# A change to a kernel

A Trainium2 kernel in raw Bass. Each change is traced through the code before it is run; then its result is given, and at the end why.

## The inputs

From the reference program:

~~~python
kernel_name = 'mk_gnn_preln_d2_gnn_r8_d3d61d'
~~~

The reference program's inputs, by name, type and shape:

~~~text
x: float32 [1250, 1024]
src: int32 [20000]
dst: int32 [20000]
edge_weight: float32 [20000]
L0_gnn_wenc: float32 [500, 1024]
L0_gnn_benc: float32 [500]
L0_gnn_wdec: float32 [1024, 500]
L0_gnn_bdec: float32 [1024]
L0_gnn_conv_weight: float32 [500, 500]
L0_gnn_lin_weight: float32 [500, 500]
L1_gnn_W: float32 [1024, 1024]
L1_gnn_b: float32 [1024]
~~~

## The kernel

This version passes the check below. Parts that the changes do not touch are left out, as marked.

~~~python
from contextlib import ExitStack
import concourse.bass as bass
from concourse import mybir
ALU = mybir.AluOpType
ACT = mybir.ActivationFunctionType
AX = mybir.AxisListType.X
F32 = mybir.dt.float32
F32R = mybir.dt.float32r
F16 = mybir.dt.float16
BF16 = mybir.dt.bfloat16
I32 = mybir.dt.int32
U32 = mybir.dt.uint32
NODES, D, F, EDGES = 1250, 1024, 500, 20000
P = 125
T = NODES // P
KD = D // 128
KF = F // P
W = 25
NW = NODES // W
WC = W * T
WT = P // W
B = 2 * P
NB = NODES // B
BW = B // W
ALIGN = 32
SLOTS = 4
ROW = SLOTS * 128
CH = EDGES // P
RING = 8
# ... lines 30 to 69 stand in the diff
          wenc, benc, wdec, bdec, wconv, wlin, w1, b1, out):
    adj = nc.dram_tensor("adj_scratch", (P, NW, 2 * WC), F32).ap()
    x1d = nc.dram_tensor("x1_scratch", (NODES, D), F32).ap()
    x_t = x.rearrange("(t p) d -> p t d", p=P)
    x1_t = x1d.rearrange("(t p) d -> p t d", p=P)
    out_t = out.rearrange("(t p) d -> p t d", p=P)
    STEPS = schedule()
    banks_of = {}
# ... lines 78 to 88 left out
    with ExitStack() as ctx:
        base = (nc.sbuf_base + 31) // 32 * 32
        def at(name, shape, dt, off):
            assert base + off <= nc.sbuf_usable_end
            return nc.alloc_sbuf_tensor_at(name, shape, dt, offset=base + off)
        def sem(name):
            return ctx.enter_context(nc.semaphore(name))
        top = [0]
        def small(name, shape, dt):
            n = 1
            for s in shape[1:]:
                n *= s
            off = top[0]
            top[0] += (n * (2 if dt in (F16, BF16) else 4) + 31) // 32 * 32
            return at(name, shape, dt, off)
        ident = small("ident", [128, 128], F32)
        lane = small("lane", [128, 128], F32)
        pcol = small("pcol", [128, 1], F32)
        ones = small("ones", [128, 2], F32)
# ... lines 108 to 114 stand in the diff
        nbias = small("nbias", [P, T], F32)
        deg = small("deg", [P, T], F32)
        dsq = small("dsq", [P, T], F32)
        dis = small("dis", [P, T], F32)
        dis_s = small("dis_s", [P, T], F32)
        dis_u = small("dis_u", [P, T], F32)
# ... lines 121 to 129 stand in the diff
        iota250 = small("iota250", [128, WC], F16)
        wbase = small("wbase", [NW, 1], F32)
        cols = small("cols", [128, 4, SLOTS, NW], F32)
        start_f = small("start_f", [NW, 1], F32)
# ... lines 134 to 136 left out
        dacc = small("dacc", [P, WC], F32)
        CST = 20480
        assert top[0] <= CST, top[0]
        R1, R2, R3, R4, R5, R6, R7 = CST, 61440, 93440, 125440, 165440, 181440, 201920
        KEEP = 209920
        h0 = at("h0", [P, T, D], F32, R1)
        we = [at(f"we{i}", [128, KD, F], F32R, R2 + 16000 * i) for i in range(2)]
        h0T = [[at(f"h0T{b}{i}", [128, KD, B], F32R, R3 + 16000 * b + 8000 * i) for i in range(2)] for b in range(2)]
        hT = [at(f"hT{i}", [P, KF, NODES], F32R, R4 + 20000 * i) for i in range(2)]
        wc = [at(f"wc{i}", [P, KF, F], F32R, R5 + 8000 * i) for i in range(2)]
# ... lines 147 to 158 left out
        o_src = [at(f"o_src{i}", [128, RING, 128], F32R, R6 + RING * WC * 4 + RING * 512 * i) for i in range(3)]
# ... lines 160 to 162 left out
        g_ = [at(f"g{i}", [P, T, F], F32R, R1 + 20000 * i) for i in range(2)]
        wl = [at(f"wl{i}", [P, KF, F], F32R, R2 + 8000 * i) for i in range(2)]
        st = [at("st_hi", [P, KF, NODES], F32R, R2 + 16000), at("st_lo", [P, KF, NODES], F32R, R5)]
# ... lines 166 to 199 stand in the diff
        xo_in = [sem(f"xo_in{i}") for i in range(2)]
        stage_out = [sem(f"stage_out{i}") for i in range(STG)]
        x1_out = [sem(f"x1_out{i}") for i in range(2)]
        out_done = [sem(f"out_done{i}") for i in range(2)]
        iotas = sem("iotas")
# ... lines 205 to 217 left out
        lo_ready = sem("lo_ready")
        pair_used = sem("pair_used")
# ... lines 220 to 226 stand in the diff
        bank_free = sem("bank_free")
        cut_hi = sem("cut_hi")
# ... lines 229 to 234 stand in the diff
        unit_ready = sem("unit_ready")
        unit_used = sem("unit_used")
# ... lines 237 to 243 stand in the diff
        bt_ready = sem("bt_ready")
        xo_ready = sem("xo_ready")
        gen_in = sem("gen_in")
        gen_fields = sem("gen_fields")
# ... lines 248 to 251 left out
        gen_deg = sem("gen_deg")
        block = ctx.enter_context(nc.Block())
        def acc_done(eng, g):
            eng.wait_ge(acc_ready, accs[g] + 1)
        def hi_done(eng, g):
            eng.wait_ge(hi_ready, his[g] + 1)
        def read_done(eng, g):
# ... lines 259 to 264 stand in the diff
                acc_done(eng, ("s", n, KF - 1))
            else:
                eng.wait_ge(unit_used, n * (T - 1) + k + 1)
        @block.sync
        def _(sp):
# ... lines 270 to 276 stand in the diff
            sp.dma_start(cut_of["wc"][0][:], wconv.rearrange("(k p) f -> p k f", p=P)).then_inc(cut_in["wc"], 16)
            def load_raw(n):
                if n >= 2:
# ... lines 280 to 289 stand in the diff
                    w = s[1]
                    sp.wait_ge(stage_ready, w + 1)
                    sp.dma_start(adj[:, w, :], stage[:, w % STG, :]).then_inc(stage_out[w % STG], 16)
                elif s[0] == "general":
# ... lines 294 to 297 left out
                    with sp.If(m != 0):
                        acc_done(sp, ("e", NB - 1, KF - 1))
                        for i, a in enumerate((nat_src, nat_dst)):
# ... lines 301 to 309 stand in the diff
                    if s[1] + 1 < NB:
# ... lines 311 to 335 stand in the diff
                        for i in range(2):
                            sp.wait_ge(x1_out[i], 16 * (T // 2))
                        sp.wait_ge(h1_ready, T)
# ... lines 339 to 349 left out
        def _(pool):
# ... lines 351 to 366 left out
            for s in STEPS:
# ... lines 368 to 373 left out
                elif s[0] == "general":
                    pool.wait_ge(missed_ready, 1)
                    m = pool.value_load(missed[0:1, 0:1], min_val=0, max_val=1)
                    with pool.If(m != 0):
# ... lines 378 to 383 left out
                        pool.wait_ge(gen_deg, NW + 1)
                    pool.wait_ge(deg_sum, NW)
                    nc.gpsimd.tensor_copy(ones[:, 1:2], ones[:, 0:1]).then_inc(deg_ready, 1)
                elif s[0] == "p":
# ... lines 388 to 398 stand in the diff
                    pool.wait_ge(xo_in[t % 2], 16 * (t // 2 + 1))
                    pool.wait_ge(bt_ready, t + 1)
                    nc.gpsimd.tensor_tensor(xo[:, t % 2, :], xo[:, t % 2, :], bt[:], ALU.add).then_inc(xo_ready, 1)
        @block.scalar
        def _(act):
# ... lines 404 to 420 stand in the diff
                elif s[0] == "t":
                    b, q = s[1:]
                    if b >= 2:
                        acc_done(act, ("e", b - 2, KF - 1))
# ... lines 425 to 427 left out
                elif s[0] == "e":
# ... lines 429 to 438 left out
                    nc.scalar.activation(hT[0][:, f, B * b:B * (b + 1)], ps, ACT.Sigmoid,
                                         bias=benc_c[:, f:f + 1]).then_inc(hi_ready, 1)
                elif s[0] == "g":
                    t = s[1]
                    acc_done(act, s)
# ... lines 444 to 456 stand in the diff
                        act.wait_ge(deg_sum, w - STG + 1)
                    nc.scalar.copy(stage[:, w % STG, :], wbank[w % 2][0:P, 0:2 * WC]).then_inc(stage_ready, 1)
                elif s[0] == "general":
                    act.wait_ge(missed_ready, 1)
                    m = act.value_load(missed[0:1, 0:1], min_val=0, max_val=1)
                    with act.If(m != 0):
                        act.wait_ge(stage_out[0], 16 * len(range(0, NW, STG)))
                        act.wait_ge(deg_sum, NW)
                        with act.Fori(0, NW) as w:
                            act.wait_ge(gen_used, CH * w + CH + 1)
                            act.wait_ge(gen_deg, w + 1)
                            nc.scalar.copy(stage[:, 0, :], wbank[0][0:P, 0:2 * WC]).then_inc(gen_stage, 1)
# ... lines 469 to 474 stand in the diff
                    act.wait_ge(raw_in[n % 2], 16 * (n // 2 + 1))
# ... lines 476 to 479 left out
                    nc.scalar.copy(units[0][:, u % UNITS, :],
                                   raw[:, n % 2, :, :, k].rearrange("p w d -> p (w d)")).then_inc(unit_hi, 1)
                elif s[0] == "s":
                    n = s[1]
                    for f in range(KF):
# ... lines 485 to 501 stand in the diff
                elif s[0] == "c":
                    k, q = s[1:]
                    c0, c1 = 4 * P * q, min(4 * P * (q + 1), NODES)
                    acc_done(act, s)
                    nc.scalar.copy(a2[0][:, k, c0:c1], bank[banks_of[s]][0:P, 0:c1 - c0]).then_inc(hi_ready, 1)
# ... lines 507 to 513 stand in the diff
                    if t >= 1:
                        act.wait_ge(xo_ready, t)
                    nc.scalar.activation(bt[:], b1_bc[:], ACT.Copy, scale=cb[:, t:t + 1]).then_inc(bt_ready, 1)
        @block.vector
        def _(dve):
            chain = [0]
            v = nc.vector
            def link(ins):
                chain[0] += 1
                ins.then_inc(vec, 1)
                dve.wait_ge(vec, chain[0])
# ... lines 525 to 538 stand in the diff
                    link(v.tensor_tensor(r, r, dis_s[:, t:t + 1], ALU.mult))
                v.scalar_tensor_tensor(m, mv[:, t, 0:1], -1.0, r, ALU.mult, ALU.mult).then_inc(rstd_ready, 1)
            dve.wait_ge(iotas, 9)
# ... lines 542 to 553 left out
            v.tensor_copy(hist[:], bank[0][0:NW // 10, 0:10]).then_inc(hist_copied, 1)
            dve.wait_ge(starts_acc, 1)
            link(v.tensor_scalar(start_f[:], bank[1][0:NW, 0:1], 1.0 / ALIGN, -(ALIGN - 1) / (2.0 * ALIGN), ALU.mult, ALU.add))
# ... lines 557 to 565 stand in the diff
                    v.tensor_tensor(parts[1][:, s[2], :], raw_w[:, s[2], :], parts[0][:, s[2], :].bitcast(F32),
                                    ALU.subtract).then_inc(cut_ready, 1)
                elif s[0] == "edges":
# ... lines 569 to 585 left out
                    for h in range(2):
                        ins = v.tensor_copy(cols[:, 2 * h:2 * h + 2, :, :].rearrange("p a b c -> p (a b c)"),
                                            bank[2 + h][:, 0:2 * SLOTS * NW])
                    ins.then_inc(cols_ready, 1)
# ... lines 590 to 596 stand in the diff
                        r = p % RING
                        if p >= RING:
# ... lines 599 to 605 stand in the diff
                    b, q = s[1:]
# ... lines 607 to 619 left out
                elif s[0] == "general":
                    dve.wait_ge(missed_ready, 1)
                    m = dve.value_load(missed[0:1, 0:1], min_val=0, max_val=1)
                    with dve.If(m != 0):
# ... lines 624 to 639 left out
                        with dve.Fori(0, NW) as w:
                            with dve.Fori(0, CH) as c:
# ... lines 642 to 644 left out
                                v.tensor_scalar(o_src[1][0:P, 0, :], iota128[0:P, :], at_c(slo), at_c(whi), ALU.is_equal, ALU.mult)
                                v.tensor_scalar(o_src[2][0:P, 0, :], iota128[0:P, :], at_c(slo), at_c(wlo), ALU.is_equal, ALU.mult)
                                v.tensor_scalar(o_key[0:P, 0, :], iota250[0:P, :], at_c(key), None,
# ... lines 648 to 654 stand in the diff
                    u = n * T + k
                    dve.wait_ge(unit_hi, u + 1)
                    v.tensor_tensor(units[1][:, u % UNITS, :], raw[:, n % 2, :, :, k].rearrange("p w d -> p (w d)"),
                                    units[0][:, u % UNITS, :].bitcast(F32), ALU.subtract).then_inc(unit_ready, 1)
                elif s[0] == "s":
                    n = s[1]
                    for f in range(KF):
                        g = ("s", n, f)
# ... lines 663 to 709 stand in the diff
                    v.tensor_reduce(csum[:], pc, AX, ALU.add).then_inc(bank_free, 1)
                    read_done(dve, s)
                    v.tensor_tensor(cb[:], csum[:], dis_u[:], ALU.mult).then_inc(cb_ready, 1)
# ... lines 713 to 719 stand in the diff
                    dve.wait_ge(xo_ready, t + 1)
# ... lines 721 to 727 left out
        def _(pe):
# ... lines 729 to 732 left out
            def product(o, lhs, rhs, first, last):
                pe.matmul(o, lhs[0], rhs[0], start=first, stop=False, skip_group_check=True)
                pe.matmul(o, lhs[0], rhs[1], start=False, stop=False, skip_group_check=True)
                return pe.matmul(o, lhs[1], rhs[0], start=False, stop=last, skip_group_check=True)
# ... lines 737 to 744 left out
            for s in STEPS:
# ... lines 746 to 755 left out
                elif s[0] == "win":
# ... lines 757 to 760 left out
                    for j in range(SLOTS):
# ... lines 762 to 771 stand in the diff
                elif s[0] == "t":
                    b, q = s[1:]
                    o = take(s)
                    pe.wait_ge(relu_ready, 2 * b + 2)
                    for i in range(2):
                        for j in range(2):
                            k, t = 2 * q + i, 2 * b + j
                            ins = pe.transpose(o[:, B * i + P * j:B * i + P * (j + 1)], h0[:, t, 128 * k:128 * (k + 1)],
                                               ident[0:P, 0:P])
                    ins.then_inc(acc_ready, 1)
# ... lines 782 to 799 stand in the diff
                elif s[0] == "general":
# ... lines 801 to 816 left out
                elif s[0] == "s":
                    n = s[1]
# ... lines 819 to 826 stand in the diff
                    for k in range(T):
                        u = n * T + k
                        pe.wait_ge(unit_ready, u + 1)
                        for f in range(KF):
                            ins = product(o[f], [g_[i][:, k, P * f:P * (f + 1)] for i in range(2)],
# ... lines 832 to 834 left out
                        if k < T - 1:
                            ins.then_inc(unit_used, 1)
                elif s[0] == "p":
                    t = s[1]
                    for i in range(2):
# ... lines 840 to 847 stand in the diff
                elif s[0] == "c":
                    k, q = s[1:]
                    o = take(s)
                    pe.wait_ge(diag_ready, k + 1)
# ... lines 852 to 862 stand in the diff
                    o = take(s)
                    pe.wait_ge(dis_ready, 1)
                    for t in range(T):
                        def add(part, k, first, last):
                            return pe.matmul(o[0:P, 2 * t:2 * t + 2], a2[part][:, k, P * t:P * (t + 1)], dis16[:, k, :],
                                             start=first, stop=last, skip_group_check=True)
                        for k in range(T - 1):
                            add(0, k, k == 0, False)
                        with pe.If(large != 0):
                            for k in range(T):
                                add(1, k, False, False)
                        ins = add(0, T - 1, False, True)
                    ins.then_inc(acc_ready, 1)
                elif s[0] == "z":
                    b, f = s[1:]
                    o = take(s)[:, 0:B]
                    pe.wait_ge(h1_ready, T)
                    def add(part, k, first, last):
                        for i in range(2):
                            ins = pe.matmul(o, h1[i][:, k, 128 * f:128 * (f + 1)], a2[part][:, k, B * b:B * (b + 1)],
# ... lines 883 to 889 left out
                    add(0, T - 1, False, True).then_inc(acc_ready, 1)
                elif s[0] == "o":
                    t = s[1]
                    for i in range(2):
# ... lines 894 to 903 stand in the diff
    import numpy as np
# ... lines 905 to 927 left out
~~~

## The check

Each version is built for the chip and then run in the instruction-level simulator with its race detector on. The run must end, and the outputs must be finite and agree with the reference within bounds. A version can fail by a data race, a semaphore race, a deadlock, NaN or inf, wrong values, a read of memory that it has not written, or a refusal by the build. The simulator fills memory that was never written with NaN and refuses most reads of bytes that still belong to an earlier tile.

## Change 1, to the kernel above

~~~diff
--- before.py
+++ after.py
@@ -30,40 +30,68 @@
 UNITS = 13
 STG = 4
 XBANKS = 6
+AFTER = 3
+LATE = 3
+ZRING = 9
 HSCALE = 1024.0
 MAGIC = 12582912.0
 EPS = 1e-5
 KEY, SLO, WHI, WLO = range(4)
 def schedule():
-    steps = [("norm", t) for t in range(T)]
-    steps += [("cut", "we", k) for k in range(KD)]
-    steps += [("edges",)]
-    windows = [("win", w) for w in range(NW)]
-    dense = []
-    for b in range(NB):
+    def norms(b):
+        return [("stats", 2 * b), ("stats", 2 * b + 1), ("norm", 2 * b), ("norm", 2 * b + 1)]
+    steps = norms(0) + [("edges",), ("hot", 0)]
+    dense = [("t", 0, q) for q in range(KD // 2)] + norms(1)
+    for b in range(1, NB):
         dense += [("t", b, q) for q in range(KD // 2)]
-        if b:
-            dense += [("e", b - 1, f) for f in range(KF)]
+        if b == 1:
+            dense += norms(2) + [("cut", "we", k) for k in range(KD)] + norms(3) + norms(4)
+        dense += [("e", b - 1, f) for f in range(KF)]
     dense += [("e", NB - 1, f) for f in range(KF)]
+    dense += [("load", "wl")]
     dense += [("cut", "wc", k) for k in range(KF)]
-    dense += [("g", t) for t in range(T)]
-    per = len(dense) / len(windows)
-    for i, w in enumerate(windows):
-        steps += [w] + dense[int(i * per):int((i + 1) * per)]
+    dense += [("g", t) for t in range(T - AFTER)]
+    cost = {"stats": 1.2, "norm": 0.4, "cut": 0.6, "t": 0.8, "e": 2.5, "g": 3.0, "load": 0.0}
+    total, spent, w = sum(cost[s[0]] for s in dense), 0.0, 0
+    for s in dense + [("end",)]:
+        while w < NW and (w * total <= spent * NW or s[0] == "end"):
+            steps += [("hot", w + 1)] * (w + 1 < NW) + [("win", w)]
+            w += 1
+        if s[0] != "end":
+            steps += [s]
+            spent += cost[s[0]]
     steps += [("general",)]
-    steps += [("cut", "wl", k) for k in range(KF)]
+    steps += [("raw", 0)]
+    for i in range(AFTER):
+        steps += [("cut", "wl", k) for k in range(KF) if k % AFTER == i]
+        steps += [("g", T - AFTER + i)]
     for n in range(NB):
-        steps += [("raw", n)] + [("unit", n, k) for k in range(T)] + [("s", n)]
+        if n:
+            steps += [("raw", n)]
+        steps += [("unit", n, k) for k in range(T)] + [("s", n)]
+        if n == 0:
+            steps += [("degrees",)]
+    steps += [("counts", 0)]
     steps += [("cut", "wd", k) for k in range(KF)]
+    steps += [("c", 0, q) for q in range(3)]
     for t in range(T):
-        steps += [("p", t), ("norm1", t)]
-    for k in range(T):
-        steps += [("counts", k)]
-        steps += [("c", k, q) for q in range(3)]
-    steps += [("cut", "w1", k) for k in range(KD)]
+        steps += [("p", t), ("stats1", t)]
+        counts = [("counts", t + 1)] + [("c", t + 1, q) for q in range(3)] if t + 1 < T - LATE else []
+        steps += counts[:2] + [("norm1", t)] + counts[2:]
+        steps += [("h1lo", t)]
+    steps += [("load", "w1")]
+    for t in range(T - LATE, T):
+        steps += [("counts", t)] + [("c", t, q) for q in range(3)]
     steps += [("flag",), ("bias",)]
     for b in range(NB):
-        steps += [("z", b, k) for k in range(KD)]
+        for k in range(1 if b else 0, KD):
+            if b == 0 and k >= KD // 2:
+                steps += [("cut", "w1", k - KD // 2)]
+            steps += [("z", b, k)]
+        if b == 0:
+            steps += [("cut", "w1", k) for k in range(KD // 2, KD)]
+        if b + 1 < NB:
+            steps += [("z", b + 1, 0)]
         steps += [("o", 2 * b + j) for j in range(2)]
     return steps
 def build(nc, x, rows_src, rows_dst, rows_w, nat_src, nat_dst, nat_w,
@@ -108,7 +136,7 @@
         bd_bc = small("bd_bc", [P, D], F32)
         b1_bc = small("b1_bc", [P, D], F32)
         benc_c = small("benc_c", [P, KF], F32)
-        stats = small("stats", [P, 2, 6], F32)
+        stats = small("stats", [P, 2, 2, 6], F32)
         mv = small("mv", [P, T, 2], F32)
         std = small("std", [P, T], F32)
         rstd = small("rstd", [P, T], F32)
@@ -121,9 +149,7 @@
         dis16 = small("dis16", [P, T, 2], F16)
         csum = small("csum", [P, T], F32)
         cb = small("cb", [P, T], F32)
-        lomax = small("lomax", [P, 3 * T], F32)
-        lomax1 = small("lomax1", [P, 1], F32)
-        flagf = small("flagf", [1, 1], F32)
+        degmax = small("degmax", [P, 1], F32)
         flag = small("flag", [1, 1], I32)
         epsc = small("epsc", [P, 1], F32)
         iota128 = small("iota128", [128, 128], F16)
@@ -166,34 +192,33 @@
         oU = R2 + 16000 + 20000
         units = [at(f"unit{i}", [P, UNITS, B], F32R, oU + (UNITS * B * 4 + 31) // 32 * 32 * i) for i in range(2)]
         raw = at("raw", [P, 2, BW, W, T], F32, R5 + 20000)
-        wd_raw = at("wd_raw", [P, KF, D], F32, R1 + 40320)
-        wd = [at(f"wd{i}", [P, KF, D], F32R, oU + 16384 * i) for i in range(2)]
-        xb = at("xb", [P, 2, D], F32, R1)
-        x1 = at("x1", [P, 2, D], F32, R1 + 8192)
-        hr = at("hr", [P, 2, D], F32, R1 + 16384)
-        h1 = [at("h1_hi", [P, T, D], F16, oU + 32768), at("h1_lo", [P, T, D], F16, R5 + 20000)]
-        oC = oU + 32768 + 20480
-        craw = at("craw", [P, 2, WT, W, T], F32, oC)
-        a2 = [at("a2_hi", [P, T, NODES], F16, R1 + 24576 + 25024), at("a2_lo", [P, T, NODES], F16, R1 + 24576)]
-        w1s = [at("w1_hi", [128, KD, D], F32R, oC), at("w1_lo", [128, KD, D], F32R, oU)]
-        xo = at("xo", [P, 2, D], F32, R1)
-        z = [at(f"z{i}", [128, KD, B], F32R, R1 + 8192 + 8000 * i) for i in range(2)]
+        a2 = [at("a2_hi", [P, T, NODES], F16, R1), at("a2_lo", [P, T, NODES], F16, R5 - 25024)]
+        x1 = at("x1", [P, 2, D], F32, R1 + 25024)
+        craw = [at("craw0", [P, WT, W, T], F32, R1 + 25024 + 8192), at("craw1", [P, WT, W, T], F32, R5 + 20000 + 20480)]
+        wd = [at("wd_hi", [P, KF, D], F32R, oU), at("wd_lo", [P, KF, D], F32R, R1 + 40320)]
+        hr = at("hr", [P, D], F32, oU + 16384)
+        h1 = [at("h1_hi", [P, T, D], F16, R5 - 25024 - 20480), at("h1_lo", [P, T, D], F16, R5 + 20000)]
+        oW = R1 + 25024
+        w1s = [at("w1_hi", [128, KD, D], F32R, oW), at("w1_lo", [128, KD, D], F32R, oW + 32768)]
+        xo = at("xo", [P, 2, D], F32, oW + 65536)
+        z = [at(f"z{i}", [128, ZRING, B], F32R, R5 + (4 * B * ZRING + 31) // 32 * 32 * i) for i in range(2)]
         bt = at("bt", [P, D], F32, R5 + 20000 + 20480)
         cut_of = {
             "we": (at("we_raw", [128, KD, F], F32, R2 + 16000), we),
             "wc": (at("wc_raw", [P, KF, F], F32, R5 + 8000), wc),
             "wl": (at("wl_raw", [P, KF, F], F32, R2 + 8000), wl),
-            "wd": (wd_raw, wd),
-            "w1": (at("w1_raw", [128, KD, D], F32, oU), w1s),
+            "wd": (at("wd_raw", [P, KF, D], F32, R1 + 40320), wd),
+            "w1": (at("w1_raw", [128, KD, D], F32, oW + 32768), w1s),
         }
-        assert oC + 32768 <= R5 + 20000 and R1 + 24576 + 50048 <= oU
+        assert oW + 65536 + 8192 <= R5 - 25024 - 20480 and R1 + 25024 + 8192 + 5024 <= R1 + 40320
         bank = [ctx.enter_context(nc.psum_tensor(f"bank{i}", [128, 512], F32)) for i in range(8)]
         wbank = bank[XBANKS:]
+        GEN_STEPS = 7
         nat_in = sem("nat_in")
         rows_in = sem("rows_in")
         small_in = sem("small_in")
         x_in = [sem(f"x_in{t}") for t in range(T)]
-        cut_in = {n: sem(f"{n}_in") for n in cut_of}
+        cut_in = {n: sem(f"{n}_in") for n in ("we", "wc", "wl", "wd", "w1_first", "w1_second")}
         raw_in = [sem(f"raw_in{i}") for i in range(2)]
         craw_in = [sem(f"craw_in{i}") for i in range(2)]
         xb_in = [sem(f"xb_in{i}") for i in range(2)]
@@ -220,7 +245,6 @@
         stage_ready = sem("stage_ready")
         deg_sum = sem("deg_sum")
         deg_ready = sem("deg_ready")
-        deg_std = sem("deg_std")
         dis_ready = sem("dis_ready")
         acc_ready = sem("acc_ready")
         hi_ready = sem("hi_ready")
@@ -229,6 +253,8 @@
         cut_ready = sem("cut_ready")
         mv_ready = sem("mv_ready")
         std_ready = sem("std_ready")
+        deg_sums = sem("deg_sums")
+        dsq_ready = sem("dsq_ready")
         rstd_ready = sem("rstd_ready")
         relu_ready = sem("relu_ready")
         unit_hi = sem("unit_hi")
@@ -237,7 +263,7 @@
         xb_ready = sem("xb_ready")
         h1_ready = sem("h1_ready")
         diag_ready = sem("diag_ready")
-        flag_max = sem("flag_max")
+        deg_large = sem("deg_large")
         flag_acc = sem("flag_acc")
         flag_ready = sem("flag_ready")
         cb_ready = sem("cb_ready")
@@ -259,6 +285,14 @@
             eng.wait_ge(bank_free, accs[g] + 1)
         def cut_done(eng, name, k):
             eng.wait_ge(cut_ready, cuts["cut", name, k] + 1)
+        def loaded(eng, name, k):
+            if name == "w1":
+                name = "w1_first" if k < KD // 2 else "w1_second"
+            eng.wait_ge(cut_in[name], 16)
+        def z_free(eng, b, k):
+            i = b * KD + k - ZRING
+            if i >= 0:
+                acc_done(eng, ("o", 2 * (i // KD) + 1, 1))
         def unit_free(eng, u):
             n, k = divmod(u, T)
             if k == T - 1:
@@ -270,7 +304,8 @@
             sp.dma_start(nat_i[:], nat_dst).then_inc(nat_in, 16)
             for t in range(T):
                 sp.dma_start(h0[:, t, :], x_t[:, t, :]).then_inc(x_in[t], 16)
-            sp.dma_start(cut_of["we"][0][:], wenc.rearrange("(k p) f -> p k f", p=128)).then_inc(cut_in["we"], 16)
+                if t == 3:
+                    sp.dma_start(cut_of["we"][0][:], wenc.rearrange("(k p) f -> p k f", p=128)).then_inc(cut_in["we"], 16)
             sp.dma_start(benc_c[:], benc).then_inc(small_in, 16)
             sp.dma_start(bd_bc[:], bdec.broadcast_to([P, D])).then_inc(small_in, 16)
             sp.dma_start(b1_bc[:], b1.broadcast_to([P, D])).then_inc(small_in, 16)
@@ -280,10 +315,15 @@
                     sp.wait_ge(unit_ready, T * (n - 1))
                 sp.dma_start(raw[:, n % 2, :, :, :].rearrange("p w d s -> p w (d s)"),
                              adj[:, BW * n:BW * (n + 1), WC:2 * WC]).then_inc(raw_in[n % 2], 16)
+            def load_x(t):
+                if t >= 2:
+                    sp.wait_ge(x1_out[t % 2], 16 * (t // 2))
+                    sp.wait_ge(relu_ready, T + t - 1)
+                sp.dma_start(x1[:, t % 2, :], x_t[:, t, :]).then_inc(xb_in[t % 2], 16)
             def load_counts(k):
                 if k >= 2:
                     acc_done(sp, ("c", k - 2, 2))
-                sp.dma_start(craw[:, k % 2, :, :, :].rearrange("p w d s -> p w (d s)"),
+                sp.dma_start(craw[k % 2][:].rearrange("p w d s -> p w (d s)"),
                              adj[:, WT * k:WT * (k + 1), 0:WC]).then_inc(craw_in[k % 2], 16)
             for s in STEPS:
                 if s[0] == "win":
@@ -301,9 +341,17 @@
                             sp.dma_start(gen_i[i][:], a).then_inc(gen_in, 16)
                         sp.dma_start(gen[0][:], nat_w).then_inc(gen_in, 16)
                         sp.wait_ge(gen_out, 16 * NW)
+                        sp.wait_ge(gen_deg, NW + 1)
+                    sp.wait_ge(deg_sum, NW)
+                elif s == ("load", "wl"):
                     acc_done(sp, ("e", NB - 1, KF - 1))
                     sp.dma_start(cut_of["wl"][0][:], wlin.rearrange("(k p) f -> p k f", p=P)).then_inc(cut_in["wl"], 16)
-                    sp.wait_ge(deg_sum, NW)
+                elif s == ("load", "w1"):
+                    acc_done(sp, ("p", T - 1, 1))
+                    for h, name in enumerate(("w1_first", "w1_second")):
+                        ks = slice(KD // 2 * h, KD // 2 * (h + 1))
+                        sp.dma_start(cut_of["w1"][0][:, ks, :],
+                                     w1.rearrange("(k p) f -> p k f", p=128)[:, ks, :]).then_inc(cut_in[name], 16)
                 elif s[0] == "raw":
                     if s[1] == 0:
                         load_raw(0)
@@ -311,25 +359,20 @@
                         load_raw(s[1] + 1)
                 elif s[0] == "s" and s[1] == NB - 1:
                     sp.wait_ge(unit_used, (NB - 1) * (T - 1) + 1)
-                    sp.dma_start(wd_raw[:], wdec.rearrange("(k p) f -> p k f", p=P)).then_inc(cut_in["wd"], 16)
+                    sp.dma_start(cut_of["wd"][0][:], wdec.rearrange("(k p) f -> p k f", p=P)).then_inc(cut_in["wd"], 16)
                     acc_done(sp, ("s", NB - 1, KF - 1))
                     load_counts(0)
                     load_counts(1)
-                elif s[0] == "p":
-                    t = s[1]
-                    if t >= 2:
-                        read_done(sp, ("p", t - 2, 1))
-                    sp.dma_start(xb[:, t % 2, :], x_t[:, t, :]).then_inc(xb_in[t % 2], 16)
-                    if t >= 1:
-                        read_done(sp, ("p", t - 1, 1))
-                        sp.dma_start(x1_t[:, t - 1, :], x1[:, (t - 1) % 2, :]).then_inc(x1_out[(t - 1) % 2], 16)
-                elif s == ("counts", 0):
-                    read_done(sp, ("p", T - 1, 1))
-                    sp.dma_start(x1_t[:, T - 1, :], x1[:, (T - 1) % 2, :]).then_inc(x1_out[(T - 1) % 2], 16)
-                    acc_done(sp, ("p", T - 1, 1))
-                    sp.dma_start(cut_of["w1"][0][:], w1.rearrange("(k p) f -> p k f", p=128)).then_inc(cut_in["w1"], 16)
-                elif s[0] == "counts" and s[1] >= 2:
-                    load_counts(s[1])
+                    load_x(0)
+                    load_x(1)
+                elif s[0] == "norm1":
+                    t = s[1]
+                    read_done(sp, ("p", t, 1))
+                    sp.dma_start(x1_t[:, t, :], x1[:, t % 2, :]).then_inc(x1_out[t % 2], 16)
+                    if t + 2 < T:
+                        load_x(t + 2)
+                elif s[0] == "c" and s[2] == 2 and s[1] + 2 < T:
+                    load_counts(s[1] + 2)
                 elif s[0] == "o":
                     t = s[1]
                     if t == 0:
@@ -388,11 +431,11 @@
                     t = s[1]
                     pool.wait_ge(small_in, 48)
                     pool.wait_ge(xb_in[t % 2], 16 * (t // 2 + 1))
-                    nc.gpsimd.tensor_tensor(xb[:, t % 2, :], xb[:, t % 2, :], bd_bc[:], ALU.add).then_inc(xb_ready, 1)
+                    nc.gpsimd.tensor_tensor(x1[:, t % 2, :], x1[:, t % 2, :], bd_bc[:], ALU.add).then_inc(xb_ready, 1)
                 elif s[0] == "counts":
                     k = s[1]
                     pool.wait_ge(craw_in[k % 2], 16 * (k // 2 + 1))
-                    diag = craw[:, k % 2, :, :, k].rearrange("p w d -> p (w d)")
+                    diag = craw[k % 2][:, :, :, k].rearrange("p w d -> p (w d)")
                     nc.gpsimd.tensor_tensor(diag, diag, ident[0:P, 0:P], ALU.add).then_inc(diag_ready, 1)
                 elif s[0] == "o":
                     t = s[1]
@@ -404,17 +447,25 @@
             for s in STEPS:
                 if s[0] == "norm":
                     t = s[1]
-                    act.wait_ge(mv_ready, t + 1)
-                    act.wait_ge(iotas, 9)
-                    nc.scalar.activation(std[:, t:t + 1], mv[:, t, 1:2], ACT.Sqrt, bias=epsc[:]).then_inc(std_ready, 1)
                     act.wait_ge(rstd_ready, t + 1)
                     nc.scalar.activation(h0[:, t, :], h0[:, t, :], ACT.Relu, bias=nbias[:, t:t + 1],
                                          scale=rstd[:, t:t + 1]).then_inc(relu_ready, 1)
+                elif s[0] in ("stats", "stats1"):
+                    t = s[1]
+                    act.wait_ge(iotas, 9)
+                    act.wait_ge(mv_ready, T * (s[0] == "stats1") + t + 1)
+                    nc.scalar.activation(std[:, t:t + 1], mv[:, t, 1:2], ACT.Sqrt, bias=epsc[:]).then_inc(std_ready, 1)
+                elif s[0] == "degrees":
+                    act.wait_ge(deg_sums, 1)
+                    nc.scalar.activation(dsq[:], deg[:], ACT.Sqrt).then_inc(dsq_ready, 1)
                 elif s[0] == "cut":
                     raw_w, parts = cut_of[s[1]]
-                    act.wait_ge(cut_in[s[1]], 16)
+                    loaded(act, s[1], s[2])
                     if s[1:] == ("w1", 0):
                         acc_done(act, ("c", T - 1, 2))
+                        for i in range(2):
+                            act.wait_ge(x1_out[i], 16 * (T // 2))
+                        act.wait_ge(h1_ready, T)
                     if s[1:] == ("wd", 0):
                         acc_done(act, ("s", NB - 1, KF - 1))
                     nc.scalar.copy(parts[0][:, s[2], :], raw_w[:, s[2], :]).then_inc(cut_hi, 1)
@@ -444,13 +495,18 @@
                     if t == 0:
                         acc_done(act, ("t", NB - 1, KD // 2 - 1))
                     nc.scalar.copy(g_[0][:, t, :], bank[banks_of[s]][0:P, 0:F]).then_inc(hi_ready, 1)
-                elif s[0] == "win":
+                elif s[0] == "hot":
                     w = s[1]
                     for j in range(SLOTS):
                         p = w * SLOTS + j
                         act.wait_ge(src_ready, p + 1)
+                        if j % 2:
+                            nc.scalar.activation(o_src[1][:, p % RING, :], o_src[0][:, p % RING, :].bitcast(F32), ACT.Copy,
+                                                 scale=cols[:, WHI, j, w:w + 1])
                         nc.scalar.activation(o_src[2][:, p % RING, :], o_src[0][:, p % RING, :].bitcast(F32), ACT.Copy,
                                              scale=cols[:, WLO, j, w:w + 1]).then_inc(lo_ready, 1)
+                elif s[0] == "win":
+                    w = s[1]
                     act.wait_ge(pair_used, SLOTS * (w + 1))
                     if w >= STG:
                         act.wait_ge(stage_out[w % STG], 16 * (w // STG))
@@ -469,6 +525,7 @@
                             act.wait_ge(gen_stage, w + 1)
                             act.dma_start(adj[:, bass.ds(w, 1), :], stage[:, 0:1, :]).then_inc(gen_out, 16)
                             act.wait_ge(gen_out, 16 * w + 16)
+                        act.wait_ge(gen_fields, GEN_STEPS + NW)
                 elif s[0] == "unit":
                     n, k = s[1:]
                     u = n * T + k
@@ -485,17 +542,12 @@
                         g = ("s", n, f)
                         acc_done(act, g)
                         nc.scalar.copy(st[0][:, f, B * n:B * (n + 1)], bank[banks_of[g]][0:P, 0:B]).then_inc(hi_ready, 1)
-                    if n == 0:
-                        act.wait_ge(deg_std, 1)
-                        nc.scalar.activation(dsq[:], deg[:], ACT.Sqrt).then_inc(deg_std, 1)
                 elif s[0] == "norm1":
                     t = s[1]
-                    act.wait_ge(mv_ready, T + t + 1)
-                    nc.scalar.activation(std[:, t:t + 1], mv[:, t, 1:2], ACT.Sqrt, bias=epsc[:]).then_inc(std_ready, 1)
                     act.wait_ge(rstd_ready, T + t + 1)
-                    if t >= 2:
-                        act.wait_ge(h1_ready, t - 1)
-                    nc.scalar.activation(hr[:, t % 2, :], x1[:, t % 2, :], ACT.Relu, bias=nbias[:, t:t + 1],
+                    if t >= 1:
+                        act.wait_ge(h1_ready, t)
+                    nc.scalar.activation(hr[:], x1[:, t % 2, :], ACT.Relu, bias=nbias[:, t:t + 1],
                                          scale=rstd[:, t:t + 1])
                     nc.scalar.activation(h1[0][:, t, :], x1[:, t % 2, :], ACT.Relu, bias=nbias[:, t:t + 1],
                                          scale=rstd[:, t:t + 1]).then_inc(relu_ready, 1)
@@ -507,7 +559,8 @@
                 elif s[0] == "z":
                     b, k = s[1:]
                     acc_done(act, s)
-                    nc.scalar.copy(z[0][:, k, :], bank[banks_of[s]][:, 0:B]).then_inc(hi_ready, 1)
+                    z_free(act, b, k)
+                    nc.scalar.copy(z[0][:, (b * KD + k) % ZRING, :], bank[banks_of[s]][:, 0:B]).then_inc(hi_ready, 1)
                 elif s[0] == "o":
                     t = s[1]
                     act.wait_ge(cb_ready, 1)
@@ -525,14 +578,14 @@
             def divide(o, tmp, a, n):
                 link(v.tensor_scalar(tmp, a, 1.0 / n, -(n - 1) / (2.0 * n), ALU.mult, ALU.add))
                 link(v.tensor_scalar(o, tmp, MAGIC, MAGIC, ALU.add, ALU.subtract))
-            def norm(t, src, scaled):
+            def statistics(t, src):
                 for i in range(2):
-                    ins = v.bn_stats(stats[:, i, :], src[:, 512 * i:512 * (i + 1)])
+                    ins = v.bn_stats(stats[:, t % 2, i, :], src[:, 512 * i:512 * (i + 1)])
                 link(ins)
-                v.bn_aggr(mv[:, t, :], stats[:].rearrange("p a b -> p (a b)")).then_inc(mv_ready, 1)
-                n = T * scaled + t + 1
-                dve.wait_ge(mv_ready, n)
-                dve.wait_ge(std_ready, n)
+                v.bn_aggr(mv[:, t, :], stats[:, t % 2, :, :].rearrange("p a b -> p (a b)")).then_inc(mv_ready, 1)
+            def norm(t, scaled):
+                dve.wait_ge(mv_ready, T * scaled + t + 1)
+                dve.wait_ge(std_ready, T * scaled + t + 1)
                 r, m = rstd[:, t:t + 1], nbias[:, t:t + 1]
                 link(v.reciprocal(r, std[:, t:t + 1]))
                 if scaled:
@@ -557,9 +610,11 @@
             link(v.tensor_scalar(start_f[:], start_f[:], MAGIC, MAGIC, ALU.add, ALU.subtract))
             v.tensor_copy(start[:], start_f[:]).then_inc(starts_ready, 1)
             for s in STEPS:
-                if s[0] == "norm":
+                if s[0] == "stats":
                     dve.wait_ge(x_in[s[1]], 16)
-                    norm(s[1], h0[:, s[1], :], 0)
+                    statistics(s[1], h0[:, s[1], :])
+                elif s[0] == "norm":
+                    norm(s[1], 0)
                 elif s[0] == "cut":
                     raw_w, parts = cut_of[s[1]]
                     dve.wait_ge(cut_hi, cuts[s] + 1)
@@ -590,7 +645,7 @@
                     dve.wait_ge(cap_acc, 1)
                     v.tensor_scalar(missed[:], bank[4][0:1, 0:1], float(EDGES), None, ALU.is_lt).then_inc(missed_ready, 1)
                     dve.wait_ge(cols_ready, 1)
-                elif s[0] == "win":
+                elif s[0] == "hot":
                     w = s[1]
                     for j in range(SLOTS):
                         p = w * SLOTS + j
@@ -599,7 +654,8 @@
                             dve.wait_ge(pair_used, p - RING + 1)
                         slo = cols[:, SLO, j, w:w + 1]
                         v.tensor_scalar(o_src[0][:, r, :], iota128[:], slo, None, ALU.is_equal).then_inc(src_ready, 1)
-                        v.tensor_scalar(o_src[1][:, r, :], iota128[:], slo, cols[:, WHI, j, w:w + 1], ALU.is_equal, ALU.mult)
+                        if j % 2 == 0:
+                            v.tensor_scalar(o_src[1][:, r, :], iota128[:], slo, cols[:, WHI, j, w:w + 1], ALU.is_equal, ALU.mult)
                         v.tensor_scalar(o_key[:, r, :], iota250[:], cols[:, KEY, j, w:w + 1], None,
                                         ALU.is_equal).then_inc(pair_ready, 1)
                 elif s[0] == "t":
@@ -648,7 +704,7 @@
                                                 ALU.is_equal).then_inc(gen_pair, 1)
                             dve.wait_ge(gen_pair, w * CH + CH)
                             v.tensor_scalar(key, key, float(-WC), None, ALU.add).then_inc(gen_fields, 1)
-                            dve.wait_ge(gen_fields, w + n[0] + 1)
+                            dve.wait_ge(gen_fields, w + GEN_STEPS + 1)
                         dve.wait_ge(gen_used, NW * CH + 1)
                 elif s[0] == "unit":
                     n, k = s[1:]
@@ -663,47 +719,44 @@
                         hi_done(dve, g)
                         v.tensor_tensor(st[1][:, f, B * n:B * (n + 1)], bank[banks_of[g]][0:P, 0:B],
                                         st[0][:, f, B * n:B * (n + 1)].bitcast(F32), ALU.subtract).then_inc(bank_free, 1)
-                    if n == 0:
-                        dve.wait_ge(deg_ready, 1)
-                        link(v.tensor_reduce(deg[:], dacc[:].rearrange("p (d s) -> p s d", s=T), AX, ALU.add))
-                        v.tensor_scalar(deg[:], deg[:], 1.0, None, ALU.add).then_inc(deg_std, 1)
-                        dve.wait_ge(deg_std, 2)
-                        link(v.reciprocal(dis[:], dsq[:]))
-                        v.tensor_scalar(dis_u[:], dis[:], 1.0 / HSCALE, None, ALU.mult)
-                        link(v.tensor_scalar(dis_s[:], dis[:], HSCALE, None, ALU.mult))
-                        link(v.tensor_copy(dis16[:, :, 0], dis_s[:]))
-                        v.tensor_tensor(dis16[:, :, 1], dis_s[:], dis16[:, :, 0], ALU.subtract).then_inc(dis_ready, 1)
-                        dve.wait_ge(dis_ready, 1)
+                elif s[0] == "degrees":
+                    dve.wait_ge(deg_ready, 1)
+                    link(v.tensor_reduce(deg[:], dacc[:].rearrange("p (d s) -> p s d", s=T), AX, ALU.add))
+                    v.tensor_scalar(deg[:], deg[:], 1.0, None, ALU.add).then_inc(deg_sums, 1)
+                    dve.wait_ge(dsq_ready, 1)
+                    link(v.reciprocal(dis[:], dsq[:]))
+                    v.tensor_scalar(dis_u[:], dis[:], 1.0 / HSCALE, None, ALU.mult)
+                    link(v.tensor_scalar(dis_s[:], dis[:], HSCALE, None, ALU.mult))
+                    link(v.tensor_copy(dis16[:, :, 0], dis_s[:]))
+                    v.tensor_tensor(dis16[:, :, 1], dis_s[:], dis16[:, :, 0], ALU.subtract).then_inc(dis_ready, 1)
+                    link(v.tensor_reduce(degmax[:], deg[:], AX, ALU.max))
+                    v.tensor_scalar(degmax[:], degmax[:], 2048.0, None, ALU.is_gt).then_inc(deg_large, 1)
+                    dve.wait_ge(flag_acc, 1)
+                    v.tensor_scalar(flag[:], bank[6][0:1, 0:1], 0.0, None, ALU.is_gt).then_inc(flag_ready, 1)
+                    dve.wait_ge(dis_ready, 1)
                 elif s[0] == "p":
                     t = s[1]
                     dve.wait_ge(xb_ready, t + 1)
-                    if t >= 2:
-                        dve.wait_ge(x1_out[t % 2], 16 * (t // 2))
-                        dve.wait_ge(relu_ready, T + t - 1)
                     for i in range(2):
                         g = ("p", t, i)
                         acc_done(dve, g)
                         ins = v.tensor_tensor(x1[:, t % 2, 512 * i:512 * (i + 1)], bank[banks_of[g]][0:P, :],
-                                              xb[:, t % 2, 512 * i:512 * (i + 1)], ALU.add).then_inc(bank_free, 1)
+                                              x1[:, t % 2, 512 * i:512 * (i + 1)], ALU.add).then_inc(bank_free, 1)
+                elif s[0] == "stats1":
+                    read_done(dve, ("p", s[1], 1))
+                    statistics(s[1], x1[:, s[1] % 2, :])
                 elif s[0] == "norm1":
-                    t = s[1]
-                    read_done(dve, ("p", t, 1))
-                    norm(t, x1[:, t % 2, :], 1)
+                    norm(s[1], 1)
+                elif s[0] == "h1lo":
+                    t = s[1]
                     dve.wait_ge(relu_ready, T + t + 1)
-                    v.tensor_tensor(h1[1][:, t, :], hr[:, t % 2, :], h1[0][:, t, :], ALU.subtract).then_inc(h1_ready, 1)
+                    v.tensor_tensor(h1[1][:, t, :], hr[:], h1[0][:, t, :], ALU.subtract).then_inc(h1_ready, 1)
                 elif s[0] == "c":
                     k, q = s[1:]
                     c0, c1 = 4 * P * q, min(4 * P * (q + 1), NODES)
                     hi_done(dve, s)
                     v.tensor_tensor(a2[1][:, k, c0:c1], bank[banks_of[s]][0:P, 0:c1 - c0], a2[0][:, k, c0:c1],
                                     ALU.subtract).then_inc(bank_free, 1)
-                elif s[0] == "flag":
-                    read_done(dve, ("c", T - 1, 2))
-                    link(v.tensor_reduce(lomax1[:], a2[1][:].rearrange("p k n -> p (k n)"), AX, ALU.max))
-                    link(v.tensor_reduce(lomax[:, 0:1], a2[1][:].rearrange("p k n -> p (k n)"), AX, ALU.min))
-                    v.scalar_tensor_tensor(lomax[:, 1:2], lomax[:, 0:1], -1.0, lomax1[:], ALU.mult, ALU.max).then_inc(flag_max, 1)
-                    dve.wait_ge(flag_acc, 1)
-                    v.tensor_scalar(flag[:], bank[6][0:1, 0:1], 0.0, None, ALU.is_gt).then_inc(flag_ready, 1)
                 elif s[0] == "bias":
                     acc_done(dve, s)
                     pc = bank[banks_of[s]][0:P, 0:2 * T].rearrange("p (t i) -> p t i", i=2)
@@ -713,7 +766,8 @@
                 elif s[0] == "z":
                     b, k = s[1:]
                     hi_done(dve, s)
-                    v.tensor_tensor(z[1][:, k, :], bank[banks_of[s]][:, 0:B], z[0][:, k, :].bitcast(F32),
+                    slot = (b * KD + k) % ZRING
+                    v.tensor_tensor(z[1][:, slot, :], bank[banks_of[s]][:, 0:B], z[0][:, slot, :].bitcast(F32),
                                     ALU.subtract).then_inc(bank_free, 1)
                 elif s[0] == "o":
                     t = s[1]
@@ -762,10 +816,10 @@
                         p = w * SLOTS + j
                         r = p % RING
                         pe.wait_ge(pair_ready, p + 1)
+                        pe.wait_ge(lo_ready, p + 1)
                         key = o_key[:, r, :]
                         pe.matmul(o[:, 0:WC], o_src[0][:, r, :], key, start=(j == 0), stop=(j == SLOTS - 1), skip_group_check=True)
                         pe.matmul(o[:, WC:2 * WC], o_src[1][:, r, :], key, start=False, stop=False, skip_group_check=True)
-                        pe.wait_ge(lo_ready, p + 1)
                         ins = pe.matmul(o[:, WC:2 * WC], o_src[2][:, r, :], key, start=False, stop=(j == SLOTS - 1),
                                         skip_group_check=True)
                         ins.then_inc(pair_used, 1)
@@ -782,18 +836,18 @@
                 elif s[0] == "e":
                     b, f = s[1:]
                     o = take(s)[0:P, 0:B]
-                    cut_done(pe, "we", KD - 1)
                     read_done(pe, ("t", b, KD // 2 - 1))
                     for k in range(KD):
+                        cut_done(pe, "we", k)
                         ins = product(o, [we[i][:, k, P * f:P * (f + 1)] for i in range(2)],
                                       [h0T[b % 2][i][:, k, :] for i in range(2)], k == 0, k == KD - 1)
                     ins.then_inc(acc_ready, 1)
                 elif s[0] == "g":
                     t = s[1]
                     o = take(s)[0:P, 0:F]
-                    cut_done(pe, "wc", KF - 1)
                     read_done(pe, ("e", t // 2, KF - 1))
                     for k in range(KF):
+                        cut_done(pe, "wc", k)
                         ins = product(o, [hT[i][:, k, P * t:P * (t + 1)] for i in range(2)],
                                       [wc[i][:, k, :] for i in range(2)], k == 0, k == KF - 1)
                     ins.then_inc(acc_ready, 1)
@@ -819,8 +873,8 @@
                     o = []
                     for f in range(KF):
                         o.append(take(("s", n, f))[0:P, 0:B])
-                        cut_done(pe, "wl", KF - 1)
                         for k in range(KF):
+                            cut_done(pe, "wl", k)
                             product(o[f], [wl[i][:, k, P * f:P * (f + 1)] for i in range(2)],
                                     [hT[i][:, k, B * n:B * (n + 1)] for i in range(2)], k == 0, False)
                     read_done(pe, ("g", T - 1))
@@ -840,8 +894,8 @@
                         g = ("p", t, i)
                         o = take(g)[0:P, :]
                         read_done(pe, ("s", t // 2, KF - 1))
-                        cut_done(pe, "wd", KF - 1)
                         for k in range(KF):
+                            cut_done(pe, "wd", k)
                             ins = product(o, [st[j][:, k, P * t:P * (t + 1)] for j in range(2)],
                                           [wd[j][:, k, 512 * i:512 * (i + 1)] for j in range(2)], k == 0, k == KF - 1)
                         ins.then_inc(acc_ready, 1)
@@ -852,11 +906,12 @@
                     tiles = range(4 * q, min(4 * q + 4, T))
                     for j, t in enumerate(tiles):
                         ins = pe.transpose(o[0:P, P * j:P * (j + 1)],
-                                           craw[:, k % 2, :, :, t].rearrange("p w d -> p (w d)"), ident[0:P, 0:P])
+                                           craw[k % 2][:, :, :, t].rearrange("p w d -> p (w d)"), ident[0:P, 0:P])
                     ins.then_inc(acc_ready, 1)
+                elif s[0] == "degrees":
+                    pe.wait_ge(deg_large, 1)
+                    pe.matmul(bank[6][0:1, 0:1], degmax[:], ones[0:P, 0:1], start=True, stop=True).then_inc(flag_acc, 1)
                 elif s[0] == "flag":
-                    pe.wait_ge(flag_max, 1)
-                    pe.matmul(bank[6][0:1, 0:1], lomax[:, 1:2], ones[0:P, 0:1], start=True, stop=True).then_inc(flag_acc, 1)
                     pe.wait_ge(flag_ready, 1)
                     large = pe.value_load(flag[0:1, 0:1], min_val=0, max_val=1)
                 elif s[0] == "bias":
@@ -894,10 +949,11 @@
                         g = ("o", t, i)
                         o = take(g)[0:P, :]
                         read_done(pe, ("z", t // 2, KD - 1))
-                        cut_done(pe, "w1", KD - 1)
                         c = P * (t % 2)
                         for k in range(KD):
-                            ins = product(o, [z[j][:, k, c:c + P] for j in range(2)],
+                            cut_done(pe, "w1", k)
+                            slot = (t // 2 * KD + k) % ZRING
+                            ins = product(o, [z[j][:, slot, c:c + P] for j in range(2)],
                                           [w1s[j][:, k, 512 * i:512 * (i + 1)] for j in range(2)], k == 0, k == KD - 1)
                         ins.then_inc(acc_ready, 1)
 def kernel(**inputs):
~~~

### Trace

1. The hunks in order.
- Constants AFTER, LATE and ZRING are added. `schedule()` is rewritten with steps stats, hot, load, degrees, stats1 and h1lo.
- `stats` becomes two slots. `lomax` goes and `degmax` comes.
- The late layout moves: a2, x1, craw, wd, hr, h1, w1s, xo, z.
- The `w1` load is split in two. Semaphores deg_sums, dsq_ready and deg_large are added.
- SP: earlier `we` and `wl` loads, `load_x`, `load_counts` at `("c",k,2)`.
- Pool adds `bd_bc` in x1 itself.
- ACT and DVE split norm into two steps, and ACT builds odd `o_src[1]`.
- The flag now comes from degrees. PE waits on cuts per k, and z uses a ring of nine.

2. Norms. `norms(0)` gives stats 0, stats 1, norm 0, norm 1. DVE statistics(1) writes slot 1 while bn_aggr(0) may still read slot 0. Is slot 0 reused too early by stats 2? norm(0) waits `mv_ready` 1 before that, so no. In the second phase stats1(t) is followed by norm1(t), which waits `mv_ready` T+t+1. ACT waits the same count before Sqrt and DVE waits `std_ready` T*scaled+t+1. Both sides count in step order, so the values match.

3. Transposes and relu. PE `t` waits `relu_ready` 2b+2. norms(1) precedes t(1), norms(2) follows t(1) and precedes t(2), and norms 3 and 4 come before e(0). ACT at t(2) waits e(0), which is earlier in the list. No engine waits for a later step of its own.

4. Hot and win. The steps start norms(0), edges, hot 0, hot 1, win 0, t(0,0).
- At hot(w+1), j=3, p=4w+7, DVE waits `pair_used` 4w, which is win(w-1), already passed by PE. For w=0 no more than 0 is needed. For w=48, hot 49 needs 192, met by win 47.
- After that only win 49 remains, so the `w + 1 < NW` guard holds.
- ACT writes odd `o_src[1]` after `src_ready` p+1, which DVE incs only after the slot wait. The following o_src[2] activation incs `lo_ready`, and ScalarE is strict FIFO.
- PE now waits both `pair_ready` and `lo_ready` before any matmul, so the ACT-written slot is covered. `cols` was written before `src_ready`. The value is 1 or 0 times WHI, as before.

5. Could PE's `t` transposes overwrite bank 4 while DVE reads it for `missed`? PE win(0) comes first and waits `pair_ready`, inc'd by DVE after the `missed` instruction. Ordered.

6. The `wl` load comes before general. It waits the last e, so R2 (we) is free: wl_raw is at R2+8000..R2+16000. The SP stall there depends on no later window, since e needs none. Where the general buffers lie is left out. Capacity is 512 per window against a mean of 400, so that branch is unlikely to run for these inputs. `GEN_STEPS = 7` against `n[0]` also rests on left-out lines in that branch.

7. `raw(0)` now precedes three g steps. raw spans 185440..205440, over o_key, o_src and stage. SP has waited `deg_sum` NW, hence stage copies and pair use. wc ends at 181440 and stays intact for g 7..9. Units (97440 up) come after those g steps, and h0T was released by e. The `wl` cuts run k = 0,3,1,2; PE waits by the `cuts` key, so the order does not matter.

8. Degrees. deg is linked, incremented, and `deg_sums` lets ACT write dsq; `dsq_ready` returns. degmax is reduced under link, compared, and `deg_large` lets PE write bank 6. That bank's last readers finished through stage_ready, deg_sum, deg_ready. DVE waits `flag_acc`. No cycle: PE's step follows s(0) and ACT's does too. Is the new flag equivalent? Each integer count, self loop included, is at most its row's degree, and fp16 is exact to 2048. With degree at most 2048 the low part is zero.

9. Late layout, in bytes from base.
- a2_hi 20480..45480; x1 45504..53696; craw0 53696..58696; wd_lo 60800..77184; st_hi 77440..97440; wd_hi 97440..113824; hr 113824..117920; h1_hi 119936..140416; a2_lo 140416..165416; st_lo 165440..185440; h1_lo 185440..205920; craw1 205920..210920.
- These are disjoint. craw1 passes KEEP=209920 by 1000 bytes, as bt already did by 96. What lies at KEEP is left out. The end stays under 212992 less the small base.
- wd_raw lands on wl. SP waits `unit_used` 9*(NB-1)+1, after the last wl product. craw and x loads wait the last s.

10. x1 ring. load_x(2) at norm1(0) waits `x1_out[0]` 16 and `relu_ready` T+1, which is relu 0 done. load_x(9) waits x1_out[1] 64 and relu T+8. DVE statistics finished before that relu via rstd. Pool waits xb_in and adds, DVE waits xb_ready and adds the bank, and `read_done` precedes stats and the store. hr is single: ACT waits `h1_ready` t before writing it, and DVE reads it after relu T+t+1.

11. Counts. Loads 0 and 1 are initial, and load k+2 comes at step c(k,2) after its acc. c(t+1) interleaves for t+1 up to 6. c(7..9) follow; load 9 is at c(7,2). At norm1(t), SP needs relu t, which follows c(t+1,0), whose craw was requested at c(t-1,2). No cycle.

12. w1. w1_hi is 45504..78272, and raw/lo is 78272..111040. The raw DMA waits p(9,1), so st_hi and wd_hi are dead. ACT's first cut waits c(9,2), both x1_out at 80, and h1_ready T. That covers x1's readers and craw0; wd_lo and st_hi died with p. xo is 111040..119232, over wd_hi's tail and hr. SP at the first o waits x1_out and h1_ready T, which closes hr.

13. z ring. z1 ends at 183464, inside st_lo, dead after p. z(1,0) has index 8, slot 8, free. z(1,1) has i=0 and waits o(1,1), issued earlier. z(2,0) has i=7, slot 7, and waits o(1,1), the last reader of index 7. z(4,0) has i=23 and waits o(5,1). Every awaited o precedes. DVE's low part follows ACT's high part through `hi_done`. bt overlaps craw1, but ACT writes it after `cb_ready`, past all c steps.

14. Weighing. Nothing printed breaks. The riskiest new access is w1_hi over x1 and craw0, closed by ACT's `x1_out`, `h1_ready` and c waits. Remaining risk sits in the left-out accounting (`accs`, `banks_of`) and KEEP. The forecast is a pass.

Verdict before the run: it passes the check (chance of passing: 82 in 100).

### Result

The version failed with a data race.

~~~text
RaceCondition: Single-core race (core 0)
READ(a2_hi_136) without proper synchronization with prior op WRITE(a2_hi_136) which is Activation instruction #589, but this READ is only synchronized with Activation instructions through #586.
Prior Instruction I-2011 : ACT TensorCopy wait:S[acc_ready]>=118 out=[dt.float16@a2_hi_136_set+11250:[[12500, 125], [1, 500]]] in=[dt.float32@bank3_set:[[512, 125], [1, 500]]]  update:S[hi_ready]++1
Current Instruction I-7614 :  PE Matmult out=[dt.float32@bank0_set:[[512, 125], [1, 2]]] in=[dt.float16@dis16_66_set+18:[[20, 125], [1, 2]], dt.float16@a2_hi_136_set+11250:[[12500, 125], [1, 125]]] start_tensor_calc=False stop_tensor_calc=True tile_size=(128, 128) tile_position=(0, 0) 
~~~

## Trying a fix

ACT instruction #589 writes `a2_hi`; offset 11250 = 9*1250 and 500 columns make it step `("c", 9, 0)`. The unordered PE read, 125 columns at the same offset into two columns of bank0, is the bias step's `add(0, T - 1, False, True)` at `t` = 0. PE issued the transposes but never waits for their copies; its ordering through #586 likely comes from bank reuse in `take`. Formerly DVE's flag step ran `read_done(dve, ("c", T - 1, 2))` before `flag_max`, and PE waited on DVE. The change computes the flag in `degrees`, so `flag_ready` no longer orders any `a2` write. PE must wait for the last c step's `bank_free`, which follows both halves. Placed in bias, that wait also covers `add(1, k, False, False)` and the later z reads.

~~~diff
--- before.py
+++ after.py
@@ -918,4 +918,5 @@
                     o = take(s)
                     pe.wait_ge(dis_ready, 1)
+                    read_done(pe, ("c", T - 1, 2))
                     for t in range(T):
                         def add(part, k, first, last):
~~~

DVE increments `bank_free` for `("c", 9, 2)` after `hi_done` and after writing `a2_lo`, so one wait orders PE behind every high and low part. All these steps precede bias on each engine, so no cycle arises, and no count changes. The z steps follow on PE and inherit the order. What remains is a fault hidden behind the first one in the z ring, the `w1` halves or the output stage; their printed waits recount correctly. Chance of passing: 87 in 100.

The patched version passed the check.

The run confirms that one wait on the last c step's `bank_free` ends the race; it was not run on a chip. The patch cures the fault, giving up overlap of bias products for k up to 8 with the last copies. The cause's "never waits for their copies" holds only for the copies after #586: the message shows PE ordered through #586. That `take` gave that order was a guess at left-out lines. The run reports no other fault.

## Why change 1 failed

The rule is that a reader on another engine needs a wait that follows the write; the Trainium skill's page "Trainium Architecture — The Big Picture" says engines synchronize only through semaphores. Until the change, `pe.wait_ge(flag_max, 1)` gave the `bias` reads that order as a side effect of computing the flag from `a2`. The race is possible on a chip too: PE could multiply stale bytes.

The trace in hindsight. Step 8 fell short. It followed `deg_large`, `flag_acc` and bank 6, asked whether the new flag has the same value, and never listed what the removed `flag_max` wait had ordered.

No step visited PE's `bias` reads. Steps 11 to 13 followed the `c` steps only as far as craw, the w1 cuts and bt. Setting `a2[part][:, k, P * t:P * (t + 1)]` beside the printed `take(s)` and `dis_ready` wait would have raised the question, since `dis_ready` is raised in `degrees`, before any `c` step, and so orders no `a2` write. What `take(s)` orders rests on left-out lines; the message shows that it does not reach the copy of `("c", 9, 0)`.

Step 14's "Nothing printed breaks" is therefore false, and so is its placing of the remaining risk in the left-out accounting and KEEP: the wait that the change removed is in the printed diff, and nothing printed in `bias` replaces it. The layout and ring figures in steps 9 and 13 hold on recount.

To carry over. When a change computes a flag from an earlier source and drops the old wait, list every later read on that engine that relied on the wait, and check that another wait, which several reads may share, still orders each, including reads inside a branch the test inputs may not take.
